# Shorter tail for the last expert: last up product split over two PSUM banks, tile-major final down products, per-tile semaphores for gathered sums

A Trainium2 kernel in raw Bass, reviewed for correctness before it was run.

## The reference

~~~python
import numpy as np
import jax
import jax.numpy as jnp
def _softmax(x, axis=-1):
    return jax.nn.softmax(x, axis=axis)
def _gelu(x):
    return jax.nn.gelu(x, approximate=True)
def _silu(x):
    return jax.nn.silu(x)
def _sigmoid(x):
    return jax.nn.sigmoid(x)
def _layernorm(x, axis=-1, eps=1e-05):
    m = jnp.mean(x, axis=axis, keepdims=True)
    v = jnp.var(x, axis=axis, keepdims=True)
    return (x - m) / jnp.sqrt(v + eps)
def _scatter_add(tgt, idx, src, axis=0):
    return tgt.at[idx].add(src)
def _segment_sum(src, seg, n):
    return jax.ops.segment_sum(src, seg, n)
kernel_name = 'mk_xattn_ffn_d1_seqx_r4_4ec89c'
def setup_inputs(seed: int=0):
    np.random.seed(seed)
    _w = jnp.asarray
    def _rec_inputs():
        import jax
        import jax.numpy as jnp
        _rk = jax.random.key(seed)
        x = 7.22e-05 + 1 * jax.random.normal(jax.random.fold_in(_rk, 1), (16, 128, 256), jnp.float32)
        _lenS = 128 - jax.random.randint(jax.random.fold_in(_rk, 7), (16,), 0, max(1, 128 // 4) + 1, jnp.int32)
        _lenS2 = 128 - jax.random.randint(jax.random.fold_in(_rk, 8), (16,), 0, max(1, 128 // 4) + 1, jnp.int32)
        _ctx_1024P = jax.random.normal(jax.random.fold_in(_rk, 11), (16, 16, 256), jnp.float32)
        _ctx_1024c = jax.random.dirichlet(jax.random.fold_in(_rk, 511), 0.3 * jnp.ones((16,), jnp.float32), (16, 128))
        _ctx_1024t = jnp.einsum('bsk,bkd->bsd', _ctx_1024c, _ctx_1024P)
        _ctx_1024t = _ctx_1024t * jax.lax.rsqrt(jnp.mean(jnp.square(_ctx_1024t)) + 1e-12) * 0.953939
        ctx_1024 = 0.00191187 + 0.999416 * (_ctx_1024t + 0.3 * jax.random.normal(jax.random.fold_in(_rk, 611), (16, 128, 256), jnp.float32))
        return (x, ctx_1024)
    x, ctx_1024 = _rec_inputs()
    def _L0_xattn_setup():
        import jax, jax.numpy as jnp
        import numpy as np
        EPS = 1e-06
        def _rmsnorm(x, w, eps=EPS):
            x32 = x.astype(jnp.float32)
            var = jnp.mean(x32 * x32, axis=-1, keepdims=True)
            return (x32 * jax.lax.rsqrt(var + eps)).astype(x.dtype) * w
        key = jax.random.key(seed)
        ks = jax.random.split(key, 6)
        B, S, K, H = (4, 512, 64, 256)
        return {'hidden_states': jax.random.normal(ks[0], (B, S, H), jnp.float32), 'memory_state': jax.random.normal(ks[1], (B, K, H), jnp.float32), 'q_w': jax.random.normal(ks[2], (H, H), jnp.float32) * (1.0 / np.sqrt(H)), 'k_w': jax.random.normal(ks[3], (H, H), jnp.float32) * (1.0 / np.sqrt(H)), 'norm_w': jnp.ones((H,), jnp.float32), 'gate_w': jax.random.normal(ks[4], (H, H), jnp.float32) * 0.02, 'gate_b': jnp.zeros((H,), jnp.float32)}
    _L0_xattn_all = _L0_xattn_setup()
    _L0_xattn_in = {k: v for k, v in _L0_xattn_all.items() if k in ('q_w', 'k_w', 'norm_w', 'gate_w', 'gate_b')}
    del _L0_xattn_all
    def _L0_ffn_setup():
        import jax, jax.numpy as jnp
        import numpy as np
        S, B, D, E, C, FF = (512, 4, 256, 8, 512, 1024)
        N = S * B
        key = jax.random.key(seed)
        ks = jax.random.split(key, 7)
        return {'hidden_states': jax.random.normal(ks[0], (S, B, D), dtype=jnp.float32), 'combine_weights': jax.random.uniform(ks[1], (N, E), dtype=jnp.float32), 'top_idx': jax.random.randint(ks[2], (C, E), 0, N, dtype=jnp.int64), 'W1': jax.random.normal(ks[3], (E, D, FF), dtype=jnp.float32) * (1.0 / np.sqrt(D)), 'b1': jnp.zeros((E, FF), dtype=jnp.float32), 'W2': jax.random.normal(ks[4], (E, FF, D), dtype=jnp.float32) * (1.0 / np.sqrt(FF)), 'b2': jnp.zeros((E, D), dtype=jnp.float32)}
    _L0_ffn_all = _L0_ffn_setup()
    _L0_ffn_in = {k: v for k, v in _L0_ffn_all.items() if k in ('combine_weights', 'top_idx', 'W1', 'b1', 'W2', 'b2')}
    del _L0_ffn_all
    return {'x': x, 'ctx_1024': ctx_1024, 'L0_xattn_q_w': _L0_xattn_in['q_w'], 'L0_xattn_k_w': _L0_xattn_in['k_w'], 'L0_xattn_norm_w': _L0_xattn_in['norm_w'], 'L0_xattn_gate_w': _L0_xattn_in['gate_w'], 'L0_xattn_gate_b': _L0_xattn_in['gate_b'], 'L0_ffn_combine_weights': _L0_ffn_in['combine_weights'], 'L0_ffn_top_idx': _L0_ffn_in['top_idx'], 'L0_ffn_W1': _L0_ffn_in['W1'], 'L0_ffn_b1': _L0_ffn_in['b1'], 'L0_ffn_W2': _L0_ffn_in['W2'], 'L0_ffn_b2': _L0_ffn_in['b2']}
def reference(x, ctx_1024, L0_xattn_q_w, L0_xattn_k_w, L0_xattn_norm_w, L0_xattn_gate_w, L0_xattn_gate_b, L0_ffn_combine_weights, L0_ffn_top_idx, L0_ffn_W1, L0_ffn_b1, L0_ffn_W2, L0_ffn_b2):
    import jax
    import jax.numpy as jnp
    def _L0_xattn_ref(hidden_states, memory_state, q_w, k_w, norm_w, gate_w, gate_b):
        import jax, jax.numpy as jnp
        import numpy as np
        EPS = 1e-06
        def _rmsnorm(x, w, eps=EPS):
            x32 = x.astype(jnp.float32)
            var = jnp.mean(x32 * x32, axis=-1, keepdims=True)
            return (x32 * jax.lax.rsqrt(var + eps)).astype(x.dtype) * w
        B, S, H = hidden_states.shape
        K = memory_state.shape[1]
        scale = 1.0 / np.sqrt(H)
        normed = _rmsnorm(hidden_states, norm_w)
        v_pool = jnp.concatenate([normed, memory_state], axis=1)
        q = jnp.einsum('bsh,oh->bso', normed, q_w)
        k = jnp.einsum('bth,oh->bto', v_pool, k_w)
        logits = jnp.einsum('bsd,btd->bst', q, k) * scale
        local = jnp.tril(jnp.ones((S, S), bool))
        mask = jnp.concatenate([local, jnp.ones((S, K), bool)], axis=1)
        logits = jnp.where(mask[None], logits, -jnp.inf)
        attn = jax.nn.softmax(logits, axis=-1)
        h_tilde = jnp.einsum('bst,bth->bsh', attn, v_pool)
        alpha = jax.nn.sigmoid(jnp.einsum('bsh,oh->bso', hidden_states, gate_w) + gate_b)
        return (1.0 - alpha) * hidden_states + alpha * h_tilde
    def _L0_ffn_ref(hidden_states, combine_weights, top_idx, W1, b1, W2, b2):
        import jax, jax.numpy as jnp
        import numpy as np
        S, B, D, E, C, FF = (512, 4, 256, 8, 512, 1024)
        N = S * B
        s, b, d = hidden_states.shape
        x = hidden_states.reshape(-1, d)
        tok = top_idx.T
        gathered = x[tok]
        h = jax.nn.gelu(jnp.einsum('ecd,edf->ecf', gathered, W1) + b1[:, None, :])
        out_e = jnp.einsum('ecf,efd->ecd', h, W2) + b2[:, None, :]
        e_ids = jnp.arange(tok.shape[0])[:, None]
        w = combine_weights[tok, e_ids]
        weighted = (out_e * w[..., None]).reshape(-1, d)
        out = jnp.zeros_like(x).at[tok.reshape(-1)].add(weighted)
        return out.reshape(s, b, d)
    x = x + _L0_xattn_ref(_layernorm(x, axis=-1), ctx_1024, L0_xattn_q_w, L0_xattn_k_w, L0_xattn_norm_w, L0_xattn_gate_w, L0_xattn_gate_b)
    x = x + _L0_ffn_ref(_layernorm(x, axis=-1), L0_ffn_combine_weights, L0_ffn_top_idx, L0_ffn_W1, L0_ffn_b1, L0_ffn_W2, L0_ffn_b2)
    return x
_drawn_inputs = setup_inputs
def setup_inputs(seed=0):
    import zlib
    import numpy as np
    out = dict(_drawn_inputs(seed))
    spreads = {'L0_xattn_norm_w': (1.0, 0.6),
     'L0_xattn_gate_b': (0.0, 0.47),
     'L0_ffn_b1': (0.0, 0.1),
     'L0_ffn_b2': (0.0, 0.1)}
    factors = {}
    for name, (base, spread) in spreads.items():
        noise = np.random.default_rng([zlib.crc32(name.encode()), seed]).standard_normal(out[name].shape)
        drawn = base * np.exp(spread * noise) if base else spread * noise
        out[name] = jnp.asarray(drawn.astype(out[name].dtype))
    for name, factor in factors.items():
        out[name] = (out[name] * factor).astype(out[name].dtype)
    return out
~~~

## The kernel before

This version passed the check below.

Parts that the change does not touch are left out, as marked.

~~~python
import concourse.bass as bass
from concourse import mybir
from contextlib import ExitStack
def build_xattn_moe(nc, x_in, ctx_in, q_w, k_w, norm_w, gate_w, gate_b, comb_w, top_idx, W1, b1, W2, b2, out):
    F32, F32R, BF16, I32, U32 = (mybir.dt.float32, mybir.dt.float32r, mybir.dt.bfloat16,
                                 mybir.dt.int32, mybir.dt.uint32)
    ALU, ACT = mybir.AluOpType, mybir.ActivationFunctionType
    ds = bass.ds
    P = 128
    NB, S, H = x_in.shape
    N = NB * S
    KH = H // P
    NPAIR = NB // 2
    SCALE = float(H) ** -0.5
    C, NE = top_idx.shape
    FF = W1.shape[2]
    NF = FF // P
    NT = C // P
    ROW = H + NE
    LN_EPS, RMS_EPS = 1e-5, 1e-6
    PIECE = 512
    W1C = KH * FF
    WC = W1C + NF * H
    X_GROUPS = ((0, 2), (2, 4), (4, 10), (10, NB))
    IDX_PARTS = 8
    NCH = 4
    CH = WC // NCH
    DUP = 1024.0
    SKIP = 4096.0
    MASKED = -1e30
    LAST = 7
    NG = 4
    assert NPAIR == LAST + 1 and NE == LAST + 1
    ctx = ExitStack()
    with ctx:
        def sb(name, shape, dt=F32):
            return ctx.enter_context(nc.sbuf_tensor(name, shape, dt))
        def sem(name):
            return ctx.enter_context(nc.semaphore(name))
        rows_dram = nc.dram_tensor("token_rows", [N, ROW], F32, kind="Internal").ap()
# ... lines 41 to 107 left out
        g32 = keysT[:, :, :, :, :].rearrange("p s f k c -> p (s f) (k c)")
        g_hi = [g_hi_own[:, 0, :], g_hi_own[:, 1, :]] + [m[:, :, :].rearrange("p k h -> p (k h)") for m in (M_hi, M_lo)]
        g_lo = [g_lo_own[:, 0, :], g_lo_own[:, 1, :]] + [m[:, :, :].rearrange("p k h -> p (k h)")
                                                         for m in (gateT_hi, gateT_lo)]
        newrow = h[:, :, :, :].rearrange("p s b h -> p (s b) h")
        banks = [ctx.enter_context(nc.psum_tensor(f"bank{i}", [P, 512], F32)) for i in range(8)]
        ps_hnT = banks[0][:, :].rearrange("p (k b t) -> p k b t", k=KH, b=2)
        ps_cT = banks[1][:, :].rearrange("p (k b t) -> p k b t", k=KH, b=2)
        ps_q = banks[2][:, :].rearrange("p (k t) -> p k t", k=KH)
        ps_log = [banks[3][:, 0:2 * S], banks[4][:, 0:2 * S]]
        ps_gate = banks[5][:, :].rearrange("p (b t) -> p b t", b=2)
        ps_pT = banks[6][:, :].rearrange("p (b j s) -> p b j s", b=2, j=2)
        ps_pv = banks[7][:, :].rearrange("p (b t) -> p b t", b=2)
        ps_up = banks[0:2]
        ps_xT = banks[2:4]
        ps_down = [b[:, 0:H] for b in banks[4:8]]
        ps_xT0 = [[banks[2 + 4 * half + k][:, 0:C // 2] for k in range(KH)] for half in range(2)]
        x_in_s = [sem(f"x_loaded{g}") for g in range(4)]
        c_in_s = [sem(f"ctx_loaded{s}") for s in range(2)]
        wts_in = sem("qk_weights_loaded")
        gatew_in = sem("gate_weight_loaded")
        bc_in = sem("broadcasts_loaded")
        nwT_in = sem("norm_w_by_partition_loaded")
        bias_in = sem("bias_loaded")
        b2_in = sem("b2_loaded")
        idx_in = sem("idx_loaded")
        idxrows_in = sem("idx_rows_loaded")
        comb_in = sem("combine_copied")
        w_in = [sem(f"w_chunk_loaded{c}") for c in range(NCH)]
        consts = sem("pool_constants")
        ident_rdy = sem("ident_ready")
# ... lines 139 to 170 left out
        mix_rdy = sem("mixed_ready")
        xh_rdy = sem("x_plus_h_ready")
        x2_rdy = sem("x2_ready")
        st2 = sem("x2_stats")
        ve_rdy = sem("x2_var_eps_ready")
        rstd_rdy = sem("x2_rstd_ready")
        shift_rdy = sem("x2_shift_ready")
        xn_rdy = sem("xn2_ready")
        x2_out = [sem(f"x2_stored{s}") for s in range(2)]
        xn_out = [sem(f"xn2_stored{s}") for s in range(2)]
        whi_rdy = sem("w_hi_ready")
        wlo0_rdy = sem("expert0_w_lo_ready")
        wlo_rdy = sem("w_lo_ready")
        xg_in = [sem(f"rows_gathered{s}") for s in range(2)]
        first_rows_in = [sem(f"first_rows_gathered{t}") for t in range(NT)]
        acc_in = sem("sums_gathered")
        scat = sem("sums_scattered")
        xT_mm = sem("rows_transposed")
        xhi_rdy = sem("x_hi_ready")
        xlo_rdy = sem("x_lo_ready")
        up_mm = sem("up_product")
        g_rdy = sem("gelu_done")
        last_g_half = sem("last_gelu_first_half")
        last_glo_half = sem("last_g_lo_first_half")
        glo_rdy = sem("g_lo_ready")
        out_mm = sem("expert_output")
        accb_rdy = sem("bias_added_to_sums")
        new_rdy = sem("new_sums_ready")
        tot_rdy = sem("slot_totals")
        skip_rdy = sem("skip_ready")
        fac_rdy = sem("factor_ready")
        sidx_rdy = sem("scatter_idx_ready")
        waits_taken = sem("waits_taken")
        block = ctx.enter_context(nc.Block(no_gpsimd_drain=True))
        def take_waits(eng):
            eng.sem_inc(waits_taken, 1)
        def each_item(eng, body):
# ... lines 208 to 222 left out
        def steps_of(e):
            if is_first(e):
                return [(0, 0), (1, 0), (0, 1), (1, 1)] + [(f, None) for f in range(2, NF)]
            return [(f, None) for f in range(NF)]
        def steps_before(e):
            return 0 if is_first(e) else NF * e + 2
        def steps_until(e):
            return NF * e + NF + 2
        def side_work(e, j):
            if is_first(e):
                return {0: None, 1: 0, 2: None, 3: 1}.get(j, j - 2)
            return j
        def step_slots(half):
            return slice(0, C) if half is None else slice(half * C // 2, (half + 1) * C // 2)
        def step_tiles(half):
# ... lines 238 to 240 left out
        def is_first(item):
            return isinstance(item, int) and item == 0
        def is_last(item):
            return isinstance(item, int) and item == LAST
        def w_chunk(e, c):
# ... lines 246 to 253 left out
        def _(sp):
# ... lines 255 to 285 left out
            rows_v = rows_dram.rearrange("(b s) r -> s b r", s=S)
            def load_lists(part):
                n = C * NE // IDX_PARTS
                row_broadcast(idx_rows[:, part * n:(part + 1) * n],
                              top_idx.rearrange("c e -> (c e)")[part * n:(part + 1) * n]).then_inc(idxrows_in, 16)
            load_lists(0)
            load_lists(1)
# ... lines 293 to 322 left out
        def _(pool):
# ... lines 324 to 327 left out
            g.memset(causal[:, :], 0.0).then_inc(consts, 1)
            pool.wait_ge(consts, 3)
            g.affine_select(out=ident[:, :], in_=ident[:, :], compare_op=ALU.not_equal, fill=1.0, base=0,
                            pattern=[[-1, P]], channel_multiplier=1).then_inc(ident_rdy, 1)
            g.affine_select(out=causal[:, 0:S], in_=causal[:, 0:S], compare_op=ALU.is_ge, fill=MASKED, base=0,
                            pattern=[[-1, S]], channel_multiplier=1).then_inc(ident_rdy, 1)
            def x_powers(b0, b1_, n):
                pool.wait_ge(st_x, n)
                g.tensor_tensor(pow_out[:, :, b0:b1_], pow_in[:, :, b0:b1_], half_neg[:, :, b0:b1_], ALU.pow)\
                    .then_inc(pow_rdy, 1)
            def normed_rows(p, s):
                pool.wait_ge(hn_rdy, 2 * p + 2)
                g.tensor_tensor(normed[:, s, :, :].rearrange("p b h -> p (b h)"),
                                hn[:, s, :, :].rearrange("p b h -> p (b h)"), norm_w_bc[:, :], ALU.mult)\
                    .then_inc(n_rdy, 1)
            x_powers(0, 2, 1)
            x_powers(2, 4, 2)
            pool.wait_ge(bc_in, 48)
            normed_rows(0, 0)
            def rstd(r, s):
                pool.wait_ge(ve_rdy, r + 1)
                g.tensor_tensor(rstd2[:, s, :], var_eps[:, s, :], half_neg[:, 0, 0:2], ALU.pow).then_inc(rstd_rdy, 1)
            def expert0_lo(p):
                pool.wait_ge(whi_rdy, p + 1)
                col = ds(p * PIECE, PIECE)
                g.tensor_tensor(w_lo[:, 0, col], w_raw[:, col], w_hi[:, 0, col].bitcast(F32), ALU.subtract)\
                    .then_inc(wlo0_rdy, 1)
            def attention(p, s, use):
                pool.wait_ge(h_rdy, 2 * p + 2)
                g.tensor_tensor(x_plus_h[:, s, :], x_all[:, ds(p * (2 * H), 2 * H)],
                                h[:, s, :, :].rearrange("p b h -> p (b h)"), ALU.add).then_inc(xh_rdy, 1)
# ... lines 359 to 361 left out
                if not is_last(p):
                    if not is_first(p):
                        pool.wait_ge(pv_mm, p)
                        take_waits(pool)
                    normed_rows(p + 1, 1 - s)
                if is_first(p):
# ... lines 368 to 373 left out
            def seen_tile(t):
                g.affine_select(out=seen[:, t, :], in_=seen[:, t, :], compare_op=ALU.is_ge, fill=DUP, base=-t,
                                pattern=[[1, C]], channel_multiplier=-NT).then_inc(seen_rdy, 1)
            pool.wait_ge(pv_mm, NPAIR)
            g.memset(seen, 1.0).then_inc(consts, 1)
            pool.wait_ge(consts, 4)
            for t in range(NT - 1):
                seen_tile(t)
            rstd(LAST, 1)
            seen_tile(NT - 1)
            expert0_lo(LAST)
            idx = bass.IndirectOffsetOnAxis
            flat = out.rearrange("b s h -> (b s) h")
            def list_of(e, t):
                return idx(idx_all[:, t, e:e + 1].bitcast(U32), 0)
            def gather_rows(e, s):
                for t in range(NT):
                    g.indirect_dma_start(xg[:, s, t, :], None, rows_dram, list_of(e, t)).then_inc(xg_in[s], 16)
            def gather_sums(e):
                for t in range(NT):
                    g.indirect_dma_start(accg[:, t, :], None, flat, list_of(e, t)).then_inc(acc_in, 16)
            def scatter_sums(e):
                for t in range(NT):
                    pool.wait_ge(new_rdy, NT * e + t + 1)
                    take_waits(pool)
                    g.indirect_dma_start(flat, idx(sidx[:, t:t + 1].bitcast(U32), 0), newrow[:, t, :], None,
                                         bounds_check=N - 1, oob_is_err=False).then_inc(scat, 16)
            pool.wait_ge(comb_in, 16)
            for s in range(2):
                pool.wait_ge(xn_out[s], 16 * (NPAIR // 2) + 16 + 16 * s)
                pool.wait_ge(x2_out[s], 16 * (NPAIR // 2) + 16)
            pool.wait_ge(idx_in, 16)
            for t in range(NT):
                g.indirect_dma_start(xg[:, 0, t, :], None, rows_dram, list_of(0, t)).then_inc(first_rows_in[t], 16)
            gather_rows(1, 1)
            def expert(e, s):
                if e > 0:
                    scatter_sums(e - 1)
                    pool.wait_ge(scat, 16 * NT * e)
                    take_waits(pool)
                gather_sums(e)
                if e + 2 < NE:
                    pool.wait_ge(fac_rdy, e + 1)
                    take_waits(pool)
                    gather_rows(e + 2, s)
            for e in range(NE):
                expert(e, e % 2)
            scatter_sums(LAST)
            pool.wait_ge(scat, 16 * NT * NE)
        @block.scalar
        def _(act):
# ... lines 425 to 432 left out
            def hn_transposed(p, s):
                act.wait_ge(hnT_mm, p + 1)
                a.copy(hnT_hi[:, s, :, :], ps_hnT.rearrange("p k b t -> p k (b t)"))
            def query(p):
                act.wait_ge(q_mm, p + 1)
                a.copy(qT[:, :, :], ps_q).then_inc(q_ev, 1)
            def context_transposed(p, s):
                act.wait_ge(cT_mm, p + 1)
                a.copy(keysT[:, s, :, :, S:2 * S].rearrange("p b k t -> p k b t"), ps_cT).then_inc(cT_ev, 1)
            def M_high(m):
                act.wait_ge(setup_mm, m + 1)
                a.activation(M_hi[:, m, :], ps_log[m], ACT.Copy, scale=norm_wT[:, m:m + 1]).then_inc(setup_ev, 1)
            act.wait_ge(warm_rdy, 1)
            a.activation(rinv[:, :], junk[:, 0:2], ACT.Copy, scale=1.0)
            act.wait_ge(nwT_in, 16)
            M_high(0)
            hn_transposed(0, 0)
# ... lines 450 to 452 left out
            context_transposed(0, 0)
            act.wait_ge(setup_mm, 3)
            a.copy(gateT_hi[:, :, :], ps_gate).then_inc(setup_ev, 1)
            hn_transposed(1, 1)
            normed_transposed(1, 1)
            def normalised_x2(r, s, use):
                act.wait_ge(xn_out[s], 16 * use + 16)
                act.wait_ge(shift_rdy, r + 1)
                for b in range(2):
                    a.activation(xn2[:, s, b, :], x2[:, s, b, :], ACT.Identity, bias=shift2[:, s, b:b + 1],
                                 scale=rstd2[:, s, b:b + 1]).then_inc(xn_rdy, 1)
            def expert0_hi(p):
                col = ds(p * PIECE, PIECE)
                a.copy(w_hi[:, 0, col], w_raw[:, col]).then_inc(whi_rdy, 1)
            def attention(p, s, use):
                for b in range(2):
                    act.wait_ge(neg_rdy, 2 * p + b + 1)
                    a.activation(probs[:, b, :], probs[:, b, :], ACT.Exp, bias=neg_mx[:, b:b + 1], scale=SCALE,
                                 accum_out=rsum[:, b:b + 1]).then_inc(exp_rdy, 1)
                if has_second_next(p):
                    hn_transposed(p + 2, s)
                act.wait_ge(pT_mm, p + 1)
                a.copy(probsT, ps_pT).then_inc(pT_ev, 1)
                if has_second_next(p):
                    normed_transposed(p + 2, s)
                act.wait_ge(gate_rdy, 2 * p + 2)
                a.activation(gate_t, gate_t, ACT.Tanh, scale=0.5).then_inc(tanh_rdy, 1)
                if not is_last(p):
                    query(p + 1)
                    context_transposed(p + 1, 1 - s)
                if is_first(p):
                    for c in range(NCH):
                        act.wait_ge(w_in[c], 16)
                if not is_last(p):
                    expert0_hi(p)
# ... lines 488 to 491 left out
            expert0_hi(NPAIR - 1)
            act.wait_ge(setup_mm, 4)
            a.copy(biasT[:, :], banks[0][:, 0:NE * NF]).then_inc(setup_ev, 1)
            def x_hi_part(e, s):
                for k in range(KH):
                    act.wait_ge(xT_mm, x_parts_before(e) + k + 1)
                    a.copy(x_hi[:, s, k, :], ps_xT[k][:, :]).then_inc(xhi_rdy, 1)
            def first_x_hi(half):
                for k in range(KH):
                    act.wait_ge(xT_mm, KH * half + k + 1)
                    a.copy(x_hi[:, 0, k, step_slots(half)], ps_xT0[half][k]).then_inc(xhi_rdy, 1)
            a.activation(rinv[:, :], junk[:, 0:2], ACT.Gelu_apprx_tanh)
            first_x_hi(0)
            def expert(e, s, use):
                for j, (f, half) in enumerate(steps_of(e)):
                    c = step_slots(half)
                    act.wait_ge(up_mm, steps_before(e) + j + 1)
                    bias = biasT[:, ds(e * NF + f, 1)]
                    if is_last(e) and j == NF - 1:
                        for part in range(2):
                            c = step_slots(part)
                            a.activation(g32[:, f % NG, c], ps_up[j % 2][:, c], ACT.Gelu_apprx_tanh, bias=bias)
                            a.activation(g_hi[f % NG][:, c], ps_up[j % 2][:, c], ACT.Gelu_apprx_tanh, bias=bias)\
                                .then_inc(last_g_half if part == 0 else g_rdy, 1)
                        continue
                    a.activation(g32[:, f % NG, c], ps_up[j % 2][:, c], ACT.Gelu_apprx_tanh, bias=bias)
                    a.activation(g_hi[f % NG][:, c], ps_up[j % 2][:, c], ACT.Gelu_apprx_tanh, bias=bias)\
                        .then_inc(g_rdy, 1)
                    if is_first(e) and j == 1:
                        first_x_hi(1)
                    part = side_work(e, j)
                    if part is not None and not is_last(e):
                        if part % 2 == 0:
                            act.wait_ge(w_in[part // 2], 16 * e + 32)
                        col = slice(part * PIECE, (part + 1) * PIECE)
                        a.copy(w_hi[:, 1 - s, col], w_raw[:, col]).then_inc(whi_rdy, 1)
                        if part == 4:
                            x_hi_part(e + 1, 1 - s)
            each_item(act, expert)
        @block.vector
        def _(dve):
# ... lines 533 to 633 left out
            def attention(p, s, use):
                last_use = use if s == 1 else use - 1
                if not is_first(p):
                    if has_second_next(p):
                        dve.wait_ge(n_rdy, p + 1)
                        take_waits(dve)
                        hn_rows(p + 2, s)
                    finish_diff(p - 1, 1 - s)
                    dve.wait_ge(pT_mm, p)
                for b in range(2):
                    dve.wait_ge(log_mm, 2 * p + b + 1)
                    take_waits(dve)
                    v.tensor_tensor_reduce(out=probs[:, b, :], in0=ps_log[b], in1=causal[:, :], scale=1.0,
                                           scalar=-3.0e38, op0=ALU.add, op1=ALU.max, accum_out=mx[:, b:b + 1])\
                        .then_inc(log_rdy, 1)
                for b in range(2):
                    dve.wait_ge(log_rdy, 2 * p + b + 1)
                    v.tensor_scalar(neg_mx[:, b:b + 1], mx[:, b:b + 1], -SCALE, None, ALU.mult).then_inc(neg_rdy, 1)
                if not is_first(p):
                    mix(p - 1)
# ... lines 654 to 709 left out
            for b in range(2):
                dve.wait_ge(last_steps, b + 3)
                x2_half = v.scalar_tensor_tensor(x2[:, last_s, b, :], diff[:, b, :], 0.5,
                                                 x_plus_h[:, last_s, b * H:(b + 1) * H], ALU.mult, ALU.add)
                x2_half.then_inc(last_steps if b == 0 else x2_rdy, 1)
            for b in range(2):
                if b == 0:
# ... lines 717 to 720 left out
            aggr2(NPAIR - 1, last_s)
            shift(NPAIR - 1, last_s)
            def first_x_lo(half):
                for k in range(KH):
                    c = step_slots(half)
                    dve.wait_ge(xhi_rdy, KH * half + k + 1)
                    v.tensor_tensor(x_lo[:, 0, k, c], ps_xT0[half][k], x_hi[:, 0, k, c].bitcast(F32), ALU.subtract)\
                        .then_inc(xlo_rdy, 1)
            first_x_lo(0)
            def x_lo_part(e, s):
                for k in range(KH):
                    dve.wait_ge(xhi_rdy, x_parts_before(e) + k + 1)
                    v.tensor_tensor(x_lo[:, s, k, :], ps_xT[k][:, :], x_hi[:, s, k, :].bitcast(F32), ALU.subtract)\
                        .then_inc(xlo_rdy, 1)
            def add_bias(e, tiles):
                dve.wait_ge(acc_in, 16 * NT * (e + 1))
                dve.wait_ge(fac_rdy, e + 1)
                for t in tiles:
                    v.scalar_tensor_tensor(accg[:, t, :], b2_bc[:, ds(e * H, H)], factor[:, t:t + 1], accg[:, t, :],
                                           ALU.mult, ALU.add).then_inc(accb_rdy, 1)
            def new_sums(e, tiles):
                dve.wait_ge(accb_rdy, NT * e + NT)
                for t in tiles:
                    dve.wait_ge(out_mm, NT * e + t + 1)
                    v.scalar_tensor_tensor(newrow[:, t, :], ps_down[t], factor[:, t:t + 1],
                                           accg[:, t, :], ALU.mult, ALU.add).then_inc(new_rdy, 1)
            TOTALS_AT = (1, 2, 3, 4)
            rows_by_expert = idx_rows[:, :].rearrange("p (c e) -> p e c", e=NE)
            def slot_total(e, t):
                v.scalar_tensor_tensor(junk[:, :], rows_by_expert[:, ds(e, 1), :].rearrange("p a c -> p (a c)"),
                                       idx_f[:, ds(t * NE + e, 1)], seen[:, t, :], ALU.is_equal, ALU.mult,
                                       accum_out=total[:, t:t + 1]).then_inc(tot_rdy, 1)
            def expert(e, s, use):
                for j, (f, half) in enumerate(steps_of(e)):
                    c = step_slots(half)
                    if j == 1 and not is_first(e):
                        new_sums(e - 1, range(NT))
                    if is_last(e) and j == NF - 1:
                        for part in range(2):
                            c = step_slots(part)
                            if part == 0:
                                dve.wait_ge(last_g_half, 1)
                            else:
                                dve.wait_ge(g_rdy, steps_until(e))
                            v.tensor_tensor(g_lo[f % NG][:, c], g32[:, f % NG, c], g_hi[f % NG][:, c].bitcast(F32),
                                            ALU.subtract).then_inc(last_glo_half if part == 0 else glo_rdy, 1)
                        continue
                    dve.wait_ge(g_rdy, steps_before(e) + j + 1)
                    v.tensor_tensor(g_lo[f % NG][:, c], g32[:, f % NG, c], g_hi[f % NG][:, c].bitcast(F32), ALU.subtract)\
                        .then_inc(glo_rdy, 1)
                    if is_first(e) and j == 1:
                        first_x_lo(1)
# ... lines 773 to 775 left out
                    if not is_last(e):
                        col = slice(part * PIECE, (part + 1) * PIECE)
                        dve.wait_ge(whi_rdy, 8 * e + 8 + part + 1)
                        v.tensor_tensor(w_lo[:, 1 - s, col], w_raw[:, col], w_hi[:, 1 - s, col].bitcast(F32),
                                        ALU.subtract).then_inc(wlo_rdy, 1)
# ... lines 781 to 792 left out
                        slot_total(e, n)
                    if part == NF - 3:
                        dve.wait_ge(tot_rdy, NT * e + NT)
                        v.tensor_tensor(factor[:, :], total[:, :],
                                        xg[:, s, :, ds(e + H, 1)].rearrange("p t a -> p (t a)"), ALU.mult)\
                            .then_inc(fac_rdy, 1)
                        v.tensor_scalar(skip_f[:, :], total[:, :], DUP, SKIP, ALU.is_ge, ALU.mult).then_inc(skip_rdy, 1)
                        dve.wait_ge(skip_rdy, e + 1)
                        if not is_first(e):
                            dve.wait_ge(scat, 16 * NT * e)
                        v.tensor_tensor(sidx[:, :], skip_f[:, :],
                                        idx_f[:, :].rearrange("p (t e) -> p t e", e=NE)[:, :, ds(e, 1)]
                                        .rearrange("p t a -> p (t a)"), ALU.add).then_inc(sidx_rdy, 1)
                        if is_first(e):
                            dve.wait_ge(b2_in, 16)
                        if is_last(e):
                            add_bias(e, range(NT))
                    if part >= NF - 2 and not is_last(e):
                        add_bias(e, range(NT // 2) if part == NF - 2 else range(NT // 2, NT))
            each_item(dve, expert)
            dve.wait_ge(sidx_rdy, NE)
            new_sums(LAST, range(NT))
        @block.tensor
        def _(pe):
            t_ = nc.tensor
            def keep_warm(n):
                for _ in range(n):
                    t_.matmul(banks[5][:, :], junk[:, 0:P], junk[:, :], start=True, stop=True)
            pe.wait_ge(warm_rdy, 1)
            keep_warm(9)
            pe.wait_ge(wts_in, 32)
            pe.wait_ge(ident_rdy, 2)
            def M_rows(m):
                for k in range(KH):
                    last = t_.matmul(ps_log[m], wts[:, 0, k, m * P:(m + 1) * P], wts[:, 1, k, :],
                                     start=(k == 0), stop=(k == KH - 1))
                last.then_inc(setup_mm, 1)
            def hn_transposes(p, s):
                pe.wait_ge(hn_rdy, 2 * p + 2)
                if not is_first(p):
                    pe.wait_ge(hnT_lo_rdy, p)
                for k in range(KH):
                    for b in range(2):
                        last = t_.transpose(ps_hnT[:, k, b, :], hn[:, s, b, k * P:(k + 1) * P], ident[:, :])
                last.then_inc(hnT_mm, 1)
            def three_passes(dst, lhs_hi, lhs_lo, rhs_hi, rhs_lo, first, last_one):
                t_.matmul(dst, lhs_hi, rhs_hi, start=first, stop=False)
                t_.matmul(dst, lhs_hi, rhs_lo, start=False, stop=False)
                return t_.matmul(dst, lhs_lo, rhs_hi, start=False, stop=last_one)
            def context_transposes(p, s, use):
                pe.wait_ge(c_in_s[s], 16 * use + 16)
                for k in range(KH):
                    for b in range(2):
                        last = t_.transpose(ps_cT[:, k, b, :], cnat[:, s, b, k * P:(k + 1) * P], ident[:, :])
                last.then_inc(cT_mm, 1)
            def query(p, s):
                pe.wait_ge(hnT_lo_rdy, p + 1)
                for m in range(KH):
                    c = slice(m * P, (m + 1) * P)
                    for k in range(KH):
                        last = three_passes(ps_q[:, m, :], M_hi[:, k, c], M_lo[:, k, c], hnT_hi[:, s, k, :],
                                            hnT_lo[:, s, k, :], k == 0, k == KH - 1)
                last.then_inc(q_mm, 1)
            M_rows(0)
            hn_transposes(0, 0)
# ... lines 858 to 862 left out
            for k in range(KH):
                for o in range(KH):
                    last = t_.transpose(ps_gate[:, k, o * P:(o + 1) * P], wts[:, 2, o, k * P:(k + 1) * P], ident[:, :])
            last.then_inc(setup_mm, 1)
            hn_transposes(1, 1)
            def attention(p, s, use):
                pe.wait_ge(q_ev, p + 1)
                pe.wait_ge(cT_ev, p + 1)
                for b in range(2):
                    if not is_first(p):
                        pe.wait_ge(log_rdy, 2 * p - 1 + b)
                    for k in range(KH):
                        last = t_.matmul(ps_log[b], qT[:, k, b * S:(b + 1) * S], keysT[:, s, b, k, :],
                                         start=(k == 0), stop=(k == KH - 1))
                    last.then_inc(log_mm, 1)
                if is_first(p):
                    pe.wait_ge(setup_lo, 3)
                else:
                    pe.wait_ge(gate_rdy, 2 * p)
                for b in range(2):
                    c = slice(b * S, (b + 1) * S)
                    for k in range(KH):
                        last = three_passes(ps_gate[:, b, :], hnT_hi[:, s, k, c], hnT_lo[:, s, k, c],
                                            gateT_hi[:, k, :], gateT_lo[:, k, :], k == 0, k == KH - 1)
                last.then_inc(gate_mm, 1)
                if has_second_next(p):
                    hn_transposes(p + 2, s)
# ... lines 890 to 892 left out
                for b in range(2):
                    for j in range(2):
                        last = t_.transpose(ps_pT[:, b, j, :], probs[:, b, j * S:(j + 1) * S], ident[:, :])
                last.then_inc(pT_mm, 1)
                if not is_last(p):
                    query(p + 1, 1 - s)
# ... lines 899 to 902 left out
                for b in range(2):
                    for j in range(2):
                        values = normed if j == 0 else cnat
                        last = t_.matmul(ps_pv[:, b, :], probsT[:, b, j, :], values[:, s, b, :],
                                         start=(j == 0), stop=(j == 1))
                last.then_inc(pv_mm, 1)
            each_pair(pe, attention)
            pe.wait_ge(bias_in, 16)
            t_.transpose(banks[0][:, 0:NE * NF], bias_rows[:, :], ident[0:NE * NF, 0:NE * NF]).then_inc(setup_mm, 1)
            def rows_transposed(e, s, rounds):
                pe.wait_ge(xg_in[s], 16 * NT * rounds)
                pe.wait_ge(xlo_rdy, x_parts_before(e))
                for k in range(KH):
                    for t in range(NT):
                        last = t_.transpose(ps_xT[k][:, t * P:(t + 1) * P], xg[:, s, t, k * P:(k + 1) * P], ident[:, :])
                    last.then_inc(xT_mm, 1)
            def w_lo_wait(e, pieces):
                if is_first(e):
# ... lines 921 to 923 left out
            def up(e, s, j):
                f, half = steps_of(e)[j]
                cols = step_slots(half)
                if not (is_first(e) and j < 2):
                    pe.wait_ge(g_rdy, steps_before(e) + j - 1)
                dst = ps_up[j % 2][:, cols]
                if f == 0:
                    w_lo_wait(e, 4)
                    for k in range(KH):
                        c = slice(k * FF, k * FF + P)
                        pe.wait_ge(xhi_rdy, x_parts_before(e) + KH * (half or 0) + k + 1)
                        t_.matmul(dst, w_hi[:, s, c], x_hi[:, s, k, cols], start=(k == 0), stop=False)
                        t_.matmul(dst, w_lo[:, s, c], x_hi[:, s, k, cols], start=False, stop=False)
                    for k in range(KH):
                        pe.wait_ge(xlo_rdy, x_parts_before(e) + KH * (half or 0) + k + 1)
                        last = t_.matmul(dst, w_hi[:, s, k * FF:k * FF + P], x_lo[:, s, k, cols], start=False,
                                         stop=(k == KH - 1))
                    last.then_inc(up_mm, 1)
                    return
                for k in range(KH):
                    c = slice(k * FF + f * P, k * FF + (f + 1) * P)
                    last = three_passes(dst, w_hi[:, s, c], w_lo[:, s, c], x_hi[:, s, k, cols], x_lo[:, s, k, cols],
                                        k == 0, k == KH - 1)
                last.then_inc(up_mm, 1)
            def down(e, s, j):
                f, half = steps_of(e)[j]
                if f == 0:
                    w_lo_wait(e, 8)
                by_halves = is_last(e) and j == -1
                if by_halves:
                    pe.wait_ge(last_glo_half, 1)
                else:
                    pe.wait_ge(glo_rdy, steps_before(e) + j + 1 if j >= 0 else steps_until(e) + j + 1)
                for t in step_tiles(half):
                    if by_halves and t == NT // 2:
                        pe.wait_ge(glo_rdy, steps_until(e))
                    if f == 0 and not is_first(e):
                        pe.wait_ge(new_rdy, NT * e - NT + t + 1)
                    g = slice(t * P, (t + 1) * P)
                    c = slice(W1C + f * H, W1C + (f + 1) * H)
                    last = three_passes(ps_down[t], g_hi[f % NG][:, g], g_lo[f % NG][:, g], w_hi[:, s, c],
                                        w_lo[:, s, c], f == 0, f == NF - 1)
                    if f == NF - 1:
                        last.then_inc(out_mm, 1)
            for s in range(2):
                pe.wait_ge(xn_out[s], 16 * (NPAIR // 2) + 16 + 16 * s)
            keep_warm(8)
            for t in range(NT):
                pe.wait_ge(first_rows_in[t], 16)
                half, col = t // (NT // 2), t % (NT // 2) * P
                for k in range(KH):
                    last = t_.transpose(ps_xT0[half][k][:, col:col + P], xg[:, 0, t, k * P:(k + 1) * P], ident[:, :])
                    if t % (NT // 2) == NT // 2 - 1:
                        last.then_inc(xT_mm, 1)
                if t % 2 == 0:
                    keep_warm(2 - t // 2)
# ... lines 980 to 982 left out
            def expert(e, s, use):
                if is_first(e):
                    down(e, s, 0)
                    up(e, s, 2)
                else:
                    up(e, s, 0)
                    down(e - 1, 1 - s, -2)
                    up(e, s, 1)
                    down(e - 1, 1 - s, -1)
                    up(e, s, 2)
                    down(e, s, 0)
                for j in range(3, len(steps_of(e))):
                    if side_work(e, j) == 4 and not is_last(e):
                        rows_transposed(e + 1, 1 - s, use + 1)
                    up(e, s, j)
                    down(e, s, j - 2)
            each_item(pe, expert)
            down(LAST, 1, -2)
            down(LAST, 1, -1)
_INS = ['x', 'ctx_1024', 'L0_xattn_q_w', 'L0_xattn_k_w', 'L0_xattn_norm_w', 'L0_xattn_gate_w', 'L0_xattn_gate_b',
        'L0_ffn_combine_weights', 'L0_ffn_top_idx', 'L0_ffn_W1', 'L0_ffn_b1', 'L0_ffn_W2', 'L0_ffn_b2']
def kernel(**inputs):
    import numpy as _np
    import concourse.bacc as _bacc
    from concourse import mybir as _mybir
    from concourse.bass_utils import run_bass_kernel_spmd as _run
    nc = _bacc.Bacc("TRN2", target_bir_lowering=False, num_devices=1)
    arrays, args = {}, []
    for name in _INS:
        a = _np.ascontiguousarray(inputs[name])
        arrays[f"in_{name}_dram"] = a
        args.append(nc.dram_tensor(f"in_{name}_dram", a.shape, _mybir.dt.from_np(a.dtype), kind="ExternalInput").ap())
    args.append(nc.dram_tensor("out_0_dram", inputs["x"].shape, _mybir.dt.float32, kind="ExternalOutput").ap())
    build_xattn_moe(nc, *args)
# ... lines 1017 to 1019 left out
~~~

## The change

The change shortens the serial tail after the last expert. The last up product is computed in two slot halves in separate PSUM banks, so ScalarE can start the GELU of the first half while TensorE computes the second. The last three down steps run tile by tile, so each output tile finishes early and its bias, sum and scatter overlap the next tile's matmuls. The gathered sums get one semaphore per tile, so VectorE waits only for the tile it needs, and Pool waits for all four gathers before it scatters.

~~~diff
--- before.py
+++ after.py
@@ -119,8 +119,9 @@
         ps_pT = banks[6][:, :].rearrange("p (b j s) -> p b j s", b=2, j=2)
         ps_pv = banks[7][:, :].rearrange("p (b t) -> p b t", b=2)
         ps_up = banks[0:2]
         ps_xT = banks[2:4]
+        ps_up_last = [banks[2], banks[1]]
         ps_down = [b[:, 0:H] for b in banks[4:8]]
         ps_xT0 = [[banks[2 + 4 * half + k][:, 0:C // 2] for k in range(KH)] for half in range(2)]
         x_in_s = [sem(f"x_loaded{g}") for g in range(4)]
         c_in_s = [sem(f"ctx_loaded{s}") for s in range(2)]
@@ -182,9 +183,10 @@
         wlo0_rdy = sem("expert0_w_lo_ready")
         wlo_rdy = sem("w_lo_ready")
         xg_in = [sem(f"rows_gathered{s}") for s in range(2)]
         first_rows_in = [sem(f"first_rows_gathered{t}") for t in range(NT)]
-        acc_in = sem("sums_gathered")
+        acc_in = [sem(f"sums_gathered{t}") for t in range(NT)]
+        last_up_half = sem("last_up_first_half")
         scat = sem("sums_scattered")
         xT_mm = sem("rows_transposed")
         xhi_rdy = sem("x_hi_ready")
         xlo_rdy = sem("x_lo_ready")
@@ -390,10 +392,13 @@
                 for t in range(NT):
                     g.indirect_dma_start(xg[:, s, t, :], None, rows_dram, list_of(e, t)).then_inc(xg_in[s], 16)
             def gather_sums(e):
                 for t in range(NT):
-                    g.indirect_dma_start(accg[:, t, :], None, flat, list_of(e, t)).then_inc(acc_in, 16)
+                    g.indirect_dma_start(accg[:, t, :], None, flat, list_of(e, t)).then_inc(acc_in[t], 16)
             def scatter_sums(e):
+                for t in range(NT):
+                    pool.wait_ge(acc_in[t], 16 * e + 16)
+                    take_waits(pool)
                 for t in range(NT):
                     pool.wait_ge(new_rdy, NT * e + t + 1)
                     take_waits(pool)
                     g.indirect_dma_start(flat, idx(sidx[:, t:t + 1].bitcast(U32), 0), newrow[:, t, :], None,
@@ -504,17 +509,21 @@
             first_x_hi(0)
             def expert(e, s, use):
                 for j, (f, half) in enumerate(steps_of(e)):
                     c = step_slots(half)
-                    act.wait_ge(up_mm, steps_before(e) + j + 1)
                     bias = biasT[:, ds(e * NF + f, 1)]
                     if is_last(e) and j == NF - 1:
                         for part in range(2):
                             c = step_slots(part)
-                            a.activation(g32[:, f % NG, c], ps_up[j % 2][:, c], ACT.Gelu_apprx_tanh, bias=bias)
-                            a.activation(g_hi[f % NG][:, c], ps_up[j % 2][:, c], ACT.Gelu_apprx_tanh, bias=bias)\
+                            if part == 0:
+                                act.wait_ge(last_up_half, 1)
+                            else:
+                                act.wait_ge(up_mm, steps_until(e))
+                            a.activation(g32[:, f % NG, c], ps_up_last[part][:, c], ACT.Gelu_apprx_tanh, bias=bias)
+                            a.activation(g_hi[f % NG][:, c], ps_up_last[part][:, c], ACT.Gelu_apprx_tanh, bias=bias)\
                                 .then_inc(last_g_half if part == 0 else g_rdy, 1)
                         continue
+                    act.wait_ge(up_mm, steps_before(e) + j + 1)
                     a.activation(g32[:, f % NG, c], ps_up[j % 2][:, c], ACT.Gelu_apprx_tanh, bias=bias)
                     a.activation(g_hi[f % NG][:, c], ps_up[j % 2][:, c], ACT.Gelu_apprx_tanh, bias=bias)\
                         .then_inc(g_rdy, 1)
                     if is_first(e) and j == 1:
@@ -732,17 +741,19 @@
                     dve.wait_ge(xhi_rdy, x_parts_before(e) + k + 1)
                     v.tensor_tensor(x_lo[:, s, k, :], ps_xT[k][:, :], x_hi[:, s, k, :].bitcast(F32), ALU.subtract)\
                         .then_inc(xlo_rdy, 1)
             def add_bias(e, tiles):
-                dve.wait_ge(acc_in, 16 * NT * (e + 1))
                 dve.wait_ge(fac_rdy, e + 1)
                 for t in tiles:
+                    dve.wait_ge(acc_in[t], 16 * e + 16)
+                    take_waits(dve)
                     v.scalar_tensor_tensor(accg[:, t, :], b2_bc[:, ds(e * H, H)], factor[:, t:t + 1], accg[:, t, :],
                                            ALU.mult, ALU.add).then_inc(accb_rdy, 1)
             def new_sums(e, tiles):
-                dve.wait_ge(accb_rdy, NT * e + NT)
                 for t in tiles:
+                    dve.wait_ge(accb_rdy, NT * e + t + 1)
                     dve.wait_ge(out_mm, NT * e + t + 1)
+                    take_waits(dve)
                     v.scalar_tensor_tensor(newrow[:, t, :], ps_down[t], factor[:, t:t + 1],
                                            accg[:, t, :], ALU.mult, ALU.add).then_inc(new_rdy, 1)
             TOTALS_AT = (1, 2, 3, 4)
             rows_by_expert = idx_rows[:, :].rearrange("p (c e) -> p e c", e=NE)
@@ -804,15 +815,18 @@
                                         idx_f[:, :].rearrange("p (t e) -> p t e", e=NE)[:, :, ds(e, 1)]
                                         .rearrange("p t a -> p (t a)"), ALU.add).then_inc(sidx_rdy, 1)
                         if is_first(e):
                             dve.wait_ge(b2_in, 16)
-                        if is_last(e):
-                            add_bias(e, range(NT))
+                    if is_last(e) and part == NF - 2:
+                        add_bias(e, range(1))
                     if part >= NF - 2 and not is_last(e):
                         add_bias(e, range(NT // 2) if part == NF - 2 else range(NT // 2, NT))
             each_item(dve, expert)
             dve.wait_ge(sidx_rdy, NE)
-            new_sums(LAST, range(NT))
+            for t in range(NT):
+                new_sums(LAST, range(t, t + 1))
+                if t + 1 < NT:
+                    add_bias(LAST, range(t + 1, t + 2))
         @block.tensor
         def _(pe):
             t_ = nc.tensor
             def keep_warm(n):
@@ -939,25 +953,42 @@
                         last = t_.matmul(dst, w_hi[:, s, k * FF:k * FF + P], x_lo[:, s, k, cols], start=False,
                                          stop=(k == KH - 1))
                     last.then_inc(up_mm, 1)
                     return
+                if is_last(e) and j == NF - 1:
+                    for part in range(2):
+                        cols = step_slots(part)
+                        for k in range(KH):
+                            c = slice(k * FF + f * P, k * FF + (f + 1) * P)
+                            last = three_passes(ps_up_last[part][:, cols], w_hi[:, s, c], w_lo[:, s, c],
+                                                x_hi[:, s, k, cols], x_lo[:, s, k, cols], k == 0, k == KH - 1)
+                        last.then_inc(last_up_half if part == 0 else up_mm, 1)
+                    return
                 for k in range(KH):
                     c = slice(k * FF + f * P, k * FF + (f + 1) * P)
                     last = three_passes(dst, w_hi[:, s, c], w_lo[:, s, c], x_hi[:, s, k, cols], x_lo[:, s, k, cols],
                                         k == 0, k == KH - 1)
                 last.then_inc(up_mm, 1)
+            def last_downs(s):
+                for t in range(NT):
+                    for f in range(NF - 3, NF):
+                        if f < NF - 1:
+                            pe.wait_ge(glo_rdy, steps_before(LAST) + f + 1)
+                        elif t < NT // 2:
+                            pe.wait_ge(last_glo_half, 1)
+                        else:
+                            pe.wait_ge(glo_rdy, steps_until(LAST))
+                        g = slice(t * P, (t + 1) * P)
+                        c = slice(W1C + f * H, W1C + (f + 1) * H)
+                        last = three_passes(ps_down[t], g_hi[f % NG][:, g], g_lo[f % NG][:, g], w_hi[:, s, c],
+                                            w_lo[:, s, c], False, f == NF - 1)
+                    last.then_inc(out_mm, 1)
             def down(e, s, j):
                 f, half = steps_of(e)[j]
                 if f == 0:
                     w_lo_wait(e, 8)
-                by_halves = is_last(e) and j == -1
-                if by_halves:
-                    pe.wait_ge(last_glo_half, 1)
-                else:
-                    pe.wait_ge(glo_rdy, steps_before(e) + j + 1 if j >= 0 else steps_until(e) + j + 1)
+                pe.wait_ge(glo_rdy, steps_before(e) + j + 1 if j >= 0 else steps_until(e) + j + 1)
                 for t in step_tiles(half):
-                    if by_halves and t == NT // 2:
-                        pe.wait_ge(glo_rdy, steps_until(e))
                     if f == 0 and not is_first(e):
                         pe.wait_ge(new_rdy, NT * e - NT + t + 1)
                     g = slice(t * P, (t + 1) * P)
                     c = slice(W1C + f * H, W1C + (f + 1) * H)
@@ -994,12 +1025,12 @@
                 for j in range(3, len(steps_of(e))):
                     if side_work(e, j) == 4 and not is_last(e):
                         rows_transposed(e + 1, 1 - s, use + 1)
                     up(e, s, j)
-                    down(e, s, j - 2)
+                    if not (is_last(e) and j == NF - 1):
+                        down(e, s, j - 2)
             each_item(pe, expert)
-            down(LAST, 1, -2)
-            down(LAST, 1, -1)
+            last_downs(1)
 _INS = ['x', 'ctx_1024', 'L0_xattn_q_w', 'L0_xattn_k_w', 'L0_xattn_norm_w', 'L0_xattn_gate_w', 'L0_xattn_gate_b',
         'L0_ffn_combine_weights', 'L0_ffn_top_idx', 'L0_ffn_W1', 'L0_ffn_b1', 'L0_ffn_W2', 'L0_ffn_b2']
 def kernel(**inputs):
     import numpy as _np
~~~

## The check

The check is the build for the chip, then a run in the instruction-level simulator with its race detector on. The run must end, and the outputs must be finite and agree with the reference within bounds. The ways it can end:

A. it passes
B. a data race: two accesses to the same memory (SBUF, PSUM or DRAM) that nothing orders, a PSUM bank conflict among them
C. a semaphore race: a wait that different increments can meet, or an increment or clear that is not ordered with a wait and can change what the wait sees
D. deadlock or hang: instructions wait on each other for ever, whether the build finds the cycle, the simulator stops, or the run times out
E. NaN or inf turns up in an output or on the way
F. wrong values: finite, but they differ from the reference by more than the check allows
G. a read of memory that was never written or still holds another tile's data, or an access out of bounds
H. the build refuses the kernel: no space, an operand or instruction that the hardware rules do not allow, or a check of the builder such as low-precision accumulation
I. the chip stops the program with an error

## The review, before the run

Constants: NF=8, NT=4, KH=2, NG=4, LAST=7. This gives `steps_before(7)`=58 and `steps_until(7)`=66.

**PSUM banks 2 and 1 (`ps_up_last`).**
- Bank 2 is `ps_xT[0]`. Its last writer is `rows_transposed(7)`, during expert 6. Its readers are `x_hi_part` on ScalarE and `x_lo_part` on VectorE.
- `up(7, s, 0)` waits for `xhi_rdy` and `xlo_rdy` for both k, so both reads are finished long before step 7. Expert 7 makes no further transposes, because of `not is_last(e)`.
- Bank 1 was last read by the GELU of step 5. `pe.wait_ge(g_rdy, steps_before(e) + j - 1)` is 64 at j=7, which covers steps 0 to 5.
- While ScalarE reads bank 2, TensorE writes bank 1 and then banks 4 to 7, so no bank is shared. Each half opens with `k == 0` as its start, in its own bank.
- Writer and reader use the same columns: part 0 is 0:256 of bank 2 and part 1 is 256:512 of bank 1.

**Counts.**
- `up_mm`: expert 0 gives 10 and seven experts give 56, total 66. Part 0 goes to `last_up_half` and part 1 to `up_mm`. ScalarE waits for 1 and 66.
- `g_rdy` and `glo_rdy` also end at 66. `last_downs` waits for 64, 65, then `last_glo_half` for t<2 or 66 for t≥2.
- `out_mm`: `down` no longer runs f=7 for the last expert, and `last_downs` gives 4 increments in tile order, 29 to 32. `new_sums` waits for 28+t+1.
- `down(7, …, 5)` is skipped at j=7, and `last_downs` takes f=5, 6, 7. No f is lost or doubled.

**Slots of g32/g_hi/g_lo.** f=7 reuses slot 3 of f=3. TensorE runs `down(7, 3)` before `up(7, 6)` and `up(7, 7)`, so `last_up_half` implies that the earlier reads are finished. f=5, 6, 7 occupy slots 1, 2, 3 and nothing overwrites them afterwards.

**Down accumulators.** Each tile has its own bank, 4+t. f=0 set start, and the tail uses `False` with stop at f=7. VectorE reads bank 4+t only after that tile's `out_mm`, while TensorE is in a later bank.

**Gathered sums: the place that deserves the least trust.**
- With per-tile waits, `new_sums(LAST, [0])` can run before tile 3's gather lands. Duplicate tokens make a scatter of tile 0 overlap that gather's DRAM rows.
- `pool.wait_ge(acc_in[t], 16 * e + 16)` for all four t, ahead of the first scatter, closes this. The next gather follows `pool.wait_ge(scat, 16 * NT * e)`.
- `accg` is regathered only after all four `new_rdy` of the previous expert, hence after VectorE's reads. This also orders the next `acc_in[t]` increments after both engines' waits. The final value is 128 on each semaphore.

**VectorE tail.**
- `accb_rdy` is incremented in tile order by VectorE alone. `new_sums` waits for NT*e+t+1, which is exactly that tile's bias add. For the last expert, tile 0 is added at part 6 and tiles 1 to 3 between the new sums, each before its use.
- `newrow` is rewritten only after `dve.wait_ge(scat, 16 * NT * e)`, 448 at e=7, so the previous scatter has read it.

**Deadlock.** `add_bias(7, [0])` blocks VectorE until tile 0's gather. That gather depends on `new_sums(6)`, which VectorE issued at j=1, and on scatters that need nothing from TensorE's tail. TensorE's last waits are met by VectorE at j=7. No cycle was found.

**Build.** Four more semaphores bring the visible count plus the omitted lines to roughly a hundred, against the 256 on the core, of which some are reserved. The wait expressions have the same form as existing ones. `s`=1 for the last expert agrees with the old `down(LAST, 1, …)`.

**Numerics.** Each output still adds f in order 0 to 7 with the same three passes.

Left over: an omitted line that still uses `acc_in` as a single semaphore, or an unseen alias of `accg`.

Chances: A 89%, B 4%, C 2%, D 2%, E 0.5%, F 1%, G 0.5%, H 1%, I 0%.

Forecast: A

## The result

The version passed the check.

## An earlier try

An earlier version of this change failed with a data race:

~~~text
RaceCondition: Single-core race (core 0)
WRITE(out_0_dram) without proper synchronization with prior op READ(out_0_dram) that updates sums_gathered1 to 128, but this WRITE only waited on sums_gathered1 >= 112. Both are SDMA packets (numbered per (queue, engine) ring, over the whole run, in the order their producers registered them): prior is packet #89 on SWDGE queue 0 (qPoolDynamic) engine 12; current is packet #92 on SWDGE queue 0 (qPoolDynamic) engine 1: different SDMA engines of one queue, and nothing but a waited semaphore orders packets across engines. Remedy: wait the earlier DMA's semaphore before issuing the later one, or ke [cut]
Prior Instruction I-676 :  PL DMACopy out=[dt.float32@x_all_set+2368:[[4096, 128], [1, 256]]] in=[dt.float32@out_0_dram_set:[[256, 2048], [1, 256]], dt.uint32@idx_all_set+15:[[32, 128], [1, 1]], R[Pool_last_index_674]] queue=qPoolDynamic mode=Copy oob_is_err=True cce_op=AluOpType.bypass single_packet=False ant_dge_precooked=False  update:S[sums_gathered1]+=16
[cut]
~~~

From that version to this one:

~~~diff
--- before.py
+++ after.py
@@ -390,18 +390,21 @@
                 return idx(idx_all[:, t, e:e + 1].bitcast(U32), 0)
             def gather_rows(e, s):
                 for t in range(NT):
                     g.indirect_dma_start(xg[:, s, t, :], None, rows_dram, list_of(e, t)).then_inc(xg_in[s], 16)
             def gather_sums(e):
                 for t in range(NT):
                     g.indirect_dma_start(accg[:, t, :], None, flat, list_of(e, t)).then_inc(acc_in[t], 16)
             def scatter_sums(e):
                 for t in range(NT):
+                    pool.wait_ge(acc_in[t], 16 * e + 16)
+                    take_waits(pool)
+                for t in range(NT):
                     pool.wait_ge(new_rdy, NT * e + t + 1)
                     take_waits(pool)
                     g.indirect_dma_start(flat, idx(sidx[:, t:t + 1].bitcast(U32), 0), newrow[:, t, :], None,
                                          bounds_check=N - 1, oob_is_err=False).then_inc(scat, 16)
             pool.wait_ge(comb_in, 16)
             for s in range(2):
                 pool.wait_ge(xn_out[s], 16 * (NPAIR // 2) + 16 + 16 * s)
                 pool.wait_ge(x2_out[s], 16 * (NPAIR // 2) + 16)
             pool.wait_ge(idx_in, 16)
~~~

## Which parts matter

Each of these was run through the same check:

- the change without its part at lines 948 to 1001 (from `def down(e, s, j):`) of the kernel before: passed the check

## Why

**Scatter against gather in `out` (decided by a run).** This is the riskiest place. The kernel before had one `acc_in` semaphore, and `add_bias` waited for `16 * NT * (e + 1)`. Any new sum therefore implied that all four gathers of that expert had landed.

With one semaphore per tile, that holds only while VectorE adds the bias to all four tiles before the first new sum. It still does so for experts 0 to 6: parts 6 and 7 of expert e run `add_bias` on all tiles, and `new_sums(e, …)` follows at j=1 of the next expert. For the last expert the tail alternates `new_sums(LAST, range(t, t + 1))` with `add_bias(LAST, range(t + 1, t + 2))`. So `new_rdy` 29, which releases the scatter of tile 0, implies only `acc_in[0]` at 128.

The earlier try lacked the wait on Pool and failed exactly here. The report names `sums_gathered1`, updated to 128 = 16·7+16, with the write known only to follow 112 = 16·6+16, the value of expert 6. The prior gather's index offset is 15 = 1·8+7, which is t=1, e=7. The check reports an unordered write to `out` after a read of `out`. The rows of two tiles overlap where both name the same token. There `seen`, `skip_f` and `sidx` send every slot but the first out of bounds, so the late gather's sum would be dropped; nothing printed shows a wrong value from this race, but the check refuses the unordered accesses.

The cure is `pool.wait_ge(acc_in[t], 16 * e + 16)` for all four t before the first scatter. Issuing both DMAs from Pool was not enough. The Trainium skill's "DMA: Bandwidth & Descriptors" page says that nothing orders DMAs across the engines except a waited completion semaphore.

**The split last up product.** Part 0 goes to bank 2 and part 1 to bank 1, so ScalarE reads the first half while TensorE writes another bank.
- Bank 2 was last used by `rows_transposed` for expert 7. Its readers increment `xhi_rdy` and `xlo_rdy`, and `up(7, s, 0)` waits for both.
- Bank 1 is free at `pe.wait_ge(g_rdy, steps_before(e) + j - 1)`, which is 64 at j=7 and so covers the GELU of step 5.

Had both halves stayed in one bank, ScalarE could read it while TensorE wrote it. "PSUM — Partial Sum Buffer" calls that a collision even at disjoint columns (not run).

**Tile-major down products.** Each tile has its own bank, 4+t. Its group was opened with start at f=0, so `last_downs` passes `False` for start. The guard `if not (is_last(e) and j == NF - 1):` drops `down(7, s, 5)`, which `last_downs` performs. Without that guard f=5 would be added twice (not run).

The run that left out the part from `def down(e, s, j):` also passed. The step-major order therefore passes this check as well, and the split up product and the per-tile semaphores do not depend on the reorder.

**Counts.** `up_mm`, `g_rdy` and `glo_rdy` each end at 10+56 = 66, because the first half of the last step goes to its own semaphore. `out_mm` gets 29 to 32 in tile order, matching `NT * e + t + 1`.

**Not settled.** No run separates the two-bank choice, the guard or the added `take_waits` calls. Nothing printed shows whether the check would object without those calls.

## On a chip

No run on a chip is shown. The skill's PSUM and DMA pages say that bank collisions and unordered DMAs can do real harm there; the code guards both by bank choice and waited semaphores. How close the chip's table-based GELU comes to the simulator's is left open by everything shown.

## The review in hindsight

The review was right, and the deciding step was naming the gathered sums as the place of least trust. It worked out that "`new_sums(LAST, [0])` can run before tile 3's gather lands" and that a scatter of tile 0 could meet that gather's rows in DRAM. It then closed the suspicion with `pool.wait_ge(acc_in[t], 16 * e + 16)`. The earlier try, which differs only by that wait and its `take_waits`, failed with that race on tile 1.

The checks of banks 1 and 2, the final counts of 66 and the skipped `down(7, s, 5)` also hold against the code. One small gap: the review did not say why the hazard is confined to the last expert. The reason is that experts 0 to 6 add the bias to all four tiles before any new sum, which the loop bounds show.

## What to carry to other kernels

When one completion semaphore for a batch of DMAs is split into one per piece, list every consumer that relied on the old wait covering the whole batch, including those on other engines that relied on it only through a chain. A scatter into the tensor that the batch reads must be ordered after every gather whose rows it may touch, not just its own piece's. Issuing both from the same queue does not order them when their packets ride different SDMA engines of that queue; here the wait on the gathers' semaphores does. In a pipelined tail, recheck such chains for the last trip separately, since its order may differ from the steady state.
